# A change to a kernel

A Trainium2 kernel in raw Bass. Each change is traced through the code before it is run; then its result is given, and at the end why.

## The inputs

From the reference program:

~~~python
kernel_name = 'mk_xattn_ffn_d2_seqx_r8_8b9961'
~~~

The reference program's inputs, by name, type and shape:

~~~text
x: float32 [32, 64, 512]
ctx_4096: float32 [32, 64, 512]
mask_1x1xSxS2_ff0: float32 [1, 1, 64, 64]
L0_xattn_Wq_w: float32 [512, 512]
L0_xattn_Wq_b: float32 [512]
L0_xattn_Wk_w: float32 [512, 512]
L0_xattn_Wk_b: float32 [512]
L0_xattn_fn_w: float32 [512]
L0_xattn_qn_w: float32 [512]
L0_xattn_kn_w: float32 [512]
L0_ffn_c1_w: float32 [16, 512]
L0_ffn_c2_w: float32 [1792, 16]
L0_ffn_w1: float32 [1792, 512]
L0_ffn_w2t: float32 [1792, 512]
L1_xattn_Wq: float32 [4096, 512]
L1_xattn_Wk: float32 [1024, 512]
L1_xattn_Wv: float32 [1024, 512]
L1_xattn_Wo: float32 [512, 4096]
L1_xattn_q_norm_w: float32 [128]
L1_xattn_k_norm_w: float32 [128]
L1_ffn_weight: float32 [512, 512]
L1_ffn_bias: float32 [512]
L1_ffn_centroids: float32 [64, 512]
L1_ffn_assignments: int32 [512]
~~~

## The kernel

This version passes the check below. Parts that the changes do not touch are left out, as marked.

~~~python
from contextlib import ExitStack
import numpy as np
import concourse.bass as bass
from concourse import mybir
F32 = mybir.dt.float32
F32R = mybir.dt.float32r
BF16 = mybir.dt.bfloat16
I32 = mybir.dt.int32
ALU = mybir.AluOpType
ACT = mybir.ActivationFunctionType
AX = mybir.AxisListType
P = 128
D = 512
KD = D // P
ROWS = 2048
S = 64
CHUNK = 512
TPC = CHUNK // P
NCH = ROWS // CHUNK
# ... lines 20 to 22 left out
QC = 448
# ... lines 24 to 28 left out
H = 32
KVH = 8
HD = 128
G = H // KVH
# ... lines 33 to 37 left out
def split_mm(pe, out, a_hi, a_lo, b_hi, b_lo, first, last):
    pe.matmul(out, a_hi, b_hi, start=first, stop=False)
    pe.matmul(out, a_lo, b_hi, start=False, stop=False)
    return pe.matmul(out, a_hi, b_lo, start=False, stop=last)
class Prep:
    def __init__(self, nc, ctx, mem):
        self.m = mem
        sem = lambda n: ctx.enter_context(nc.semaphore(n))
        self.var = sem("ln_var_steps")
        self.rstd, self.norm, self.ps = sem("ln_rstd"), sem("ln_norm"), sem("xT_ps")
        self.hi, self.lo = sem("xT_hi_done"), sem("xT_lo_done")
    def dve_stats(self, dve, p, cn):
        m = self.m
        for t in range(TPC):
            ins = dve.bn_stats(m.ln_st[:, t, :], m.x[:, bass.ts(cn * TPC + t, D)])
        ins.then_inc(self.var, 1)
        dve.wait_ge(self.var, 3 * p + 1)
        dve.memset(m.ln_ve[:, :], LN_EPS)
        for t in range(TPC):
            ins = dve.bn_aggr(m.ln_mv[:, t, :], m.ln_st[:, t, :])
        ins.then_inc(self.var, 1)
        dve.wait_ge(self.var, 3 * p + 2)
        dve.tensor_scalar(m.ln_ve[:, :], m.ln_mv[:, :, 1], LN_EPS, None, ALU.add).then_inc(self.var, 1)
    def pool_rstd(self, pool, p):
        m = self.m
        pool.wait_ge(self.var, 3 * p + 3)
        pool.tensor_tensor(m.ln_rs[:, :], m.ln_ve[:, :], m.neg_half[:, 0:TPC], ALU.pow).then_inc(self.rstd, 1)
    def dve_norm(self, dve, p, cn):
        m = self.m
        dve.wait_ge(self.rstd, p + 1)
        for t in range(TPC):
# ... lines 69 to 92 stand in the diff
    m = Mem()
    sb = lambda n, s, d=F32: ctx.enter_context(nc.sbuf_tensor(n, s, d))
    m.x = sb("x_res", [P, NT * D])
    m.xT_hi, m.xT_lo = sb("xT_hi", [P, KD, CHUNK], F32R), sb("xT_lo", [P, KD, CHUNK], F32R)
# ... lines 97 to 99 left out
    m.neg_half = sb("neg_half", [P, TPC * G])
# ... lines 101 to 103 left out
    m.bank = [ctx.enter_context(nc.psum_tensor(f"bank{i}", [P, 512], F32)) for i in range(8)]
    return m
def stage_l0_attention(nc, m, prep, fw, a):
    with ExitStack() as ctx:
        sb = lambda n, s, d=F32: ctx.enter_context(nc.sbuf_tensor("a0_" + n, s, d))
        sem = lambda n: ctx.enter_context(nc.semaphore("a0_" + n))
        bq_bank, bk_bank, bxT, bcT, bqT, bkT, b_s, b_att = m.bank
# ... lines 111 to 118 left out
        fnw, wqk = sb("fnw", [P, D]), sb("wqk", [P, D])
# ... lines 120 to 123 left out
        xT_hi, cT_hi, qT_hi, kT_hi = (m.xT_hi[:, :, n * P:(n + 1) * P] for n in range(4))
        xT_lo, cT_lo, qT_lo, kT_lo = (m.xT_lo[:, :, n * P:(n + 1) * P] for n in range(4))
        qb, kb, kw, sq = sb("qb", [P, D]), sb("kb", [P, D]), sb("kw", [P, D]), sb("sq", [P, D])
        prob = sb("prob", [P, P])
# ... lines 128 to 131 left out
        qrs = sb("qrs", [P, 1])
# ... lines 133 to 140 left out
        s_xT, s_cT, s_xTh, s_cTh, s_cTl = sem("xT_ps"), sem("cT_ps"), sem("xT_hi_ok"), sem("cT_hi_ok"), sem("xcT_ok")
# ... lines 142 to 144 left out
        s_qT, s_kT, s_qTh, s_kTh, s_kTl = sem("qT_ps"), sem("kT_ps"), sem("qT_hi_ok"), sem("kT_hi_ok"), sem("qkT_ok")
        s_s, s_nmx, s_p, s_rden = sem("s_ps"), sem("scores_max_steps"), sem("prob_ok"), sem("rden_ok")
# ... lines 147 to 150 left out
        def run(body, tail=None):
            def go(eng):
                body(0, first=True)
                with eng.Fori(1, NT - 2) as n:
                    body(n)
                body(NT - 2, ahead=False)
                body(NT - 1, ahead=False, project=False)
                if tail:
                    tail(NT - 1)
            return go
# ... lines 161 to 179 left out
        def _(pool):
# ... lines 181 to 191 left out
            def normalise(n):
                pool.wait_ge(xc_in, (n + 1) * 32)
                pool.tensor_tensor(cw, craw[:, bass.ts(n % 2, D)], fnw[:, :], ALU.mult).then_inc(s_cw, 1)
# ... lines 195 to 198 left out
            def features_lo(n):
                pool.wait_ge(s_f, n + 1)
                pool.tensor_tensor(f_lo[:, bass.ts(n % RING, D)], f, f_hi[:, bass.ts(n % RING, D)],
                                   ALU.subtract).then_inc(s_fl, 1)
            def project_qk(n):
                pool.wait_ge(s_kb, n + 1)
                pool.tensor_tensor(kw[:, :], kb[:, :], wqk[:, :], ALU.mult).then_inc(s_kw, 1)
                pool.wait_ge(s_qkve, n + 1)
                pool.tensor_tensor(qkrs[:, :], qkve[:, :], m.neg_half[:, 0:2], ALU.pow).then_inc(s_qkrs, 1)
            def body(n, first=False, ahead=True, project=True):
                if ahead:
                    normalise(n + 2)
                if project:
                    project_qk(n + 1)
                if project and not ahead:
                    prep.pool_rstd(pool, 0)
                if ahead:
                    features_lo(n + 2)
                pool.wait_ge(w1h_ok, n + 1)
                pool.tensor_tensor(fw.w1_lo[:, bass.ts(n, QC)], w1_raw[:, :], fw.w1_hi[:, bass.ts(n, QC)],
                                   ALU.subtract).then_inc(w1l_ok, 1)
                if project and not ahead:
                    split_c1_c2()
# ... lines 222 to 226 left out
            def split_c1_c2():
                pool.wait_ge(ch_ok, 2)
                pool.tensor_tensor(fw.c1_lo[:, :, :], fw.c1_raw[:, :, :], fw.c1_hi[:, :, :], ALU.subtract).then_inc(cl_ok, 1)
                pool.wait_ge(cl_ok, 1)
                pool.tensor_tensor(fw.c2st[64:96, :], fw.c2_raw[64:96, :], fw.c2st[64:96, :], ALU.subtract).then_inc(cl_ok, 1)
# ... lines 232 to 234 left out
        def _(act):
# ... lines 236 to 240 left out
            act.dma_start(wqk[:, :], a.l0_knw.partition_broadcast(P)).then_inc(const_in, 16)
            act.dma_start(w1_raw[:, :], a.w1[:, 0:QC]).then_inc(w1_in, 16)
            def normalise(n):
# ... lines 244 to 248 left out
                act.activation(f_hi[:, bass.ts(n % RING, D)], cw, ACT.Copy, scale=crs[:, :]).then_inc(s_f, 1)
# ... lines 250 to 260 left out
            def scale_keys(n):
                act.wait_ge(s_kw, n + 1)
                act.wait_ge(s_qkrs, n + 1)
                act.activation(kn, kw[:, :], ACT.Copy, scale=qkrs[:, 1:2]).then_inc(s_kn, 1)
            def qk_T(n):
                act.wait_ge(s_qT, n + 1)
                act.copy(qT_hi[:, :, :], blk(bqT)).then_inc(s_qTh, 1)
                act.wait_ge(s_kT, n + 1)
                act.copy(kT_hi[:, :, :], blk(bkT)).then_inc(s_kTh, 1)
            def body(n, first=False, ahead=True, project=True):
                if ahead:
                    normalise(n + 2)
                if project:
                    squares(n + 1)
                act.wait_ge(s_nmx, n * 2 + 2)
                act.activation(prob[:, :], prob[:, :], ACT.Exp, bias=nmx[:, :], accum_out=den[:, :]).then_inc(s_p, 1)
                if not first:
                    act.wait_ge(w1l_ok, n)
                    act.dma_start(w1_raw[:, :], a.w1[:, bass.ts(n, QC)]).then_inc(w1_in, 16)
                if ahead:
                    rows_T(n + 2)
                if project:
                    scale_keys(n + 1)
                if ahead:
                    features_T(n + 2)
                if project:
                    qk_T(n + 1)
                else:
                    prep.act_hi(act, 0, m.bank[2:6])
                act.wait_ge(s_pT, n + 1)
                act.copy(pT_hi[:, :], b_pT).then_inc(s_pTh, 1)
                act.wait_ge(w1_in, (n + 1) * 16)
                act.copy(fw.w1_hi[:, bass.ts(n, QC)], w1_raw[:, :]).then_inc(w1h_ok, 1)
                if project and not ahead:
                    act.wait_ge(c_in, 96)
                    act.copy(fw.c1_hi[:, :, :], fw.c1_raw[:, :, :]).then_inc(ch_ok, 1)
                    act.copy(fw.c2st[:, :], fw.c2_raw[0:RK3, :]).then_inc(ch_ok, 1)
# ... lines 298 to 311 left out
        def _(dve):
            def normalise(n):
# ... lines 314 to 320 left out
                dve.tensor_scalar(ve[:, :], mv[:, 1:2], LN_EPS, None, ALU.add).then_inc(s_ve, 1)
                dve.wait_ge(s_css, n + 1)
                dve.tensor_scalar(cve[:, :], css[:, :], 1.0 / D, L0_EPS, ALU.mult, ALU.add).then_inc(s_cve, 1)
                dve.wait_ge(s_rs, n + 1)
                dve.tensor_scalar(xn, xt, mv[:, 0:1], rs[:, :], ALU.subtract, ALU.mult).then_inc(s_xn, 1)
            def rows_T(n):
# ... lines 327 to 329 left out
                dve.tensor_tensor(cT_lo[:, :, :], blk(bcT), cT_hi[:, :, :], ALU.subtract).then_inc(s_cTl, 1)
# ... lines 331 to 348 left out
            def body(n, first=False, ahead=True, project=True):
                if ahead:
                    normalise(n + 2)
                if project:
                    biases(n + 1)
                dve.wait_ge(s_s, n + 1)
                dve.scalar_tensor_tensor(prob[:, :], b_s[:, 0:P], qrs[:, :], off[:, :], ALU.mult, ALU.add).then_inc(s_nmx, 1)
                dve.wait_ge(s_nmx, n * 2 + 1)
                dve.tensor_reduce(nmx[:, :], prob[:, :], AX.X, ALU.max, negate=True).then_inc(s_nmx, 1)
                if project:
                    mean_squares(n + 1)
                if not first:
                    attended(n - 1)
                if ahead:
                    rows_T(n + 2)
                if not first:
                    dve.wait_ge(s_x, n)
                dve.wait_ge(s_p, n + 1)
                dve.reciprocal(rden[:, :], den[:, :]).then_inc(s_rden, 1)
                if project:
                    dve.wait_ge(s_qkrs, n + 2)
                    dve.tensor_copy(qrs[:, :], qkrs[:, 0:1])
                    if not ahead:
                        prep.dve_stats(dve, 0, 0)
                    qk_T(n + 1)
                    if not ahead:
                        prep.dve_norm(dve, 0, 0)
                else:
                    prep.dve_lo(dve, 0, m.bank[2:6])
                dve.wait_ge(s_pTh, n + 1)
                dve.tensor_tensor(pT_lo[:, :], b_pT, pT_hi[:, :], ALU.subtract).then_inc(s_pTl, 1)
# ... lines 380 to 401 left out
        def _(pe):
# ... lines 403 to 436 left out
            def body(n, first=False, ahead=True, project=True):
                if project:
                    project_qk(n + 1)
                pe.wait_ge(s_kTl, n + 1)
                if not first:
                    pe.wait_ge(s_pTl, n)
                for k in range(KD):
                    ins = split_mm(pe, b_s[:, 0:P], qT_hi[:, k, :], qT_lo[:, k, :], kT_hi[:, k, :], kT_lo[:, k, :],
                                   k == 0, k == KD - 1)
                ins.then_inc(s_s, 1)
                if ahead:
                    rows_T(n + 2)
                if not first:
                    attend(n - 1)
                if project:
                    q_T(n + 1)
                else:
                    prep.pe_transpose(pe, 0, m.bank[2:6])
                pe.wait_ge(s_p, n + 1)
                pe.transpose(b_pT, prob[:, :], m.ident[:, :]).then_inc(s_pT, 1)
                if project:
                    k_T(n + 1)
# ... lines 459 to 466 left out
def stage_sparse_ffn(nc, m, prep, fw, a):
    with ExitStack() as ctx:
        sb = lambda n, s, d=F32: ctx.enter_context(nc.sbuf_tensor("f0_" + n, s, d))
        sem = lambda n: ctx.enter_context(nc.semaphore("f0_" + n))
        bank = m.bank
        i_banks, h_banks, hT_banks, o_banks = bank[0:2], bank[2:4], bank[4:6], bank[6:8]
        low_bank = bank[7]
        prep_banks = [bank[0], bank[1], bank[4], bank[5]]
# ... lines 475 to 479 left out
        PW = NI * D // NP
# ... lines 481 to 498 left out
        def _(sp):
# ... lines 500 to 503 left out
            sp.wait_ge(prep.ps, (NCH + 1) * KD)
            sp.dma_start(m.xln[:, :, :], a.l1_wq[0]).then_inc(m.next_in, 16)
        @block.gpsimd
        def _(pool):
# ... lines 508 to 511 left out
            def rank_marks(n, q):
                pool.wait_ge(s_eq, n * NQ + q + 1)
                pool.tensor_tensor(rank[q % 2][:, :].rearrange("p (b s) -> p b s", s=SPARSE),
                                   eq[q % 2][:, :].rearrange("p (b s) -> p b s", s=SPARSE),
                                   desc[:, :].unsqueeze(1).broadcast_to([P, BPQ, SPARSE]), ALU.mult).then_inc(s_rank, 1)
            def split_w2(n):
                cols = slice(n * PW, (n + 1) * PW)
                pool.wait_ge(wh_ok, n + 1)
                pool.tensor_tensor(w2_lo[:, cols], raw[n % 2], w2_hi[:, cols], ALU.subtract).then_inc(wl_ok, 1)
# ... lines 521 to 559 left out
        def _(dve):
            blocks = lambda ap: ap.rearrange("p (b s) -> p b s", s=SPARSE)
            def find_max(n, q):
# ... lines 563 to 565 left out
                dve.tensor_reduce(bmax[q % 2][:, :], inter, AX.X, ALU.max).then_inc(s_max, 1)
# ... lines 567 to 570 left out
            def select(n, q):
# ... lines 572 to 574 left out
                dve.tensor_reduce(rmax[q % 2][:, :], rk, AX.X, ALU.max).then_inc(s_rmax, 1)
# ... lines 576 to 580 left out
                dve.scalar_tensor_tensor(h[:, q * QC:(q + 1) * QC], h_banks[q % 2][:, 0:QC], 0.0, rank[q % 2][:, :],
                                         ALU.max, ALU.mult).then_inc(s_hm, 1)
            def hidden_lo(n, g):
                w = TG[g].stop - TG[g].start
                dve.wait_ge(s_hTh, n * NQ + g + 1)
                dve.tensor_tensor(hT_lo[:, TG[g], :], hT_banks[g % 2][:, 0:w * P].rearrange("p (j s) -> p j s", s=P),
                                  hT_hi[:, TG[g], :], ALU.subtract).then_inc(s_hTl, 1)
            def add_out(n, odd):
                dve.wait_ge(s_o, n + 1)
                xt = m.x[:, bass.ts(n, D)]
                dve.tensor_tensor(xt, o_banks[odd][:, :], xt, ALU.add).then_inc(s_x, 1)
            def chunk(c, first=False):
                dve.wait_ge(s_lowh, c + 1)
                dve.tensor_tensor(low[32:64, :], low_bank[32:64, :], low[32:64, :], ALU.subtract).then_inc(s_lowl, 1)
# ... lines 595 to 618 left out
        def _(pe):
# ... lines 620 to 627 left out
            def out_rows(n, g, odd, free=True, split=False):
# ... lines 629 to 633 left out
                for j in range(TG[g].start, TG[g].stop):
                    cols = slice(j * D, (j + 1) * D)
# ... lines 636 to 639 left out
            def block_scores(c, t, n, q, before, first):
                cols = slice(q * QC, (q + 1) * QC)
# ... lines 642 to 645 left out
                pe.matmul(i_banks[q % 2][:, 0:QC], low[:, t * P:(t + 1) * P], c2st[:, cols], start=True, stop=True).then_inc(s_i, 1)
            def hidden(n, q, t, before):
                rows, cols = slice(t * P, (t + 1) * P), slice(q * QC, (q + 1) * QC)
# ... lines 649 to 654 left out
            def chunk(c, first=False):
                for k in range(KD):
                    ins = split_mm(pe, low_bank[0:RK3, :], c1_hi[:, k, :], c1_lo[:, k, :], m.xT_hi[:, k, :], m.xT_lo[:, k, :],
                                   k == 0, k == KD - 1)
                ins.then_inc(s_low, 1)
                for t in range(TPC):
# ... lines 661 to 673 left out
                    if t == TPC - 1:
                        pe.wait_ge(s_eq, (n + 1) * NQ)
                        pe.wait_ge(s_hTl, n * NQ)
                        prep.pe_transpose(pe, c + 1, prep_banks)
                    if before:
                        out_rows(n - 1, NQ - 1, **old)
                prep.wait_ready(pe, c + 1)
                pe.wait_ge(s_x, (c + 1) * TPC - 2)
            chunk(0, first=True)
            with pe.Fori(1, NCH) as c:
# ... lines 684 to 689 left out
def stage_l1_attention(nc, m, prep, a):
    p0 = NCH
    with ExitStack() as ctx:
        sb = lambda n, s, d=F32: ctx.enter_context(nc.sbuf_tensor("a1_" + n, s, d))
        sem = lambda n: ctx.enter_context(nc.semaphore("a1_" + n))
        bank = m.bank
        q_raw, kv_raw, o_raw = sb("q_raw", [P, KD, G * HD]), sb("kv_raw", [P, KD, 2 * HD]), sb("o_raw", [P, G, D])
        wq_hi, wq_lo = sb("wq_hi", [P, KD, G * HD], F32R), sb("wq_lo", [P, KD, G * HD], F32R)
        wkv_hi, wkv_lo = sb("wkv_hi", [P, KD, 2 * HD], F32R), sb("wkv_lo", [P, KD, 2 * HD], F32R)
        wo_hi, wo_lo = sb("wo_hi", [P, G, D], F32R), sb("wo_lo", [P, G, D], F32R)
        craw = sb("craw", [P, KD, CHUNK])
        cT_hi, cT_lo = sb("cT_hi", [P, KD, CHUNK], F32R), sb("cT_lo", [P, KD, CHUNK], F32R)
        qT_hi, qT_lo = sb("qT_hi", [P, G, CHUNK], F32R), sb("qT_lo", [P, G, CHUNK], F32R)
# ... lines 703 to 709 stand in the diff
        oT_hi, oT_lo = sb("oT_hi", [P, TPC, G * P], F32R), sb("oT_lo", [P, TPC, G * P], F32R)
        mask, wqk, knw = sb("mask", [P, P]), sb("wqk", [P, 1]), sb("knw", [P, 1])
        kss, kve, krs = sb("kss", [P, TPC]), sb("kve", [P, TPC]), sb("krs", [P, TPC])
        qss, qve, qrs = sb("qss", [P, TPC * G]), sb("qve", [P, TPC * G]), sb("qrs", [P, TPC * G])
        nmx, den, rden = sb("nmx", [P, TPC * G]), sb("den", [P, TPC * G]), sb("rden", [P, TPC * G])
# ... lines 715 to 717 left out
        woh_ok, wol_ok, s_cTh, s_cTl = sem("wo_hi_ok"), sem("wo_ok"), sem("cT_hi_ok"), sem("cT_ok")
        s_kv, s_kvact, s_vl, s_kve, s_krs, s_kn = (sem("kv_ps"), sem("kv_act"), sem("v_ok"), sem("kve_ok"),
                                                   sem("krs_ok"), sem("kn_ok"))
        s_kT, s_kTh, s_kTl = sem("kT_ps"), sem("kT_hi_ok"), sem("kT_ok")
# ... lines 722 to 739 stand in the diff
                sp.dma_start(q_raw[:, :, :], a.l1_wq[n % KVH]).then_inc(q_in, 16)
                sp.dma_start(kv_raw[:, :, :], a.l1_wkv[n % KVH]).then_inc(kv_in, 16)
            sp.dma_start(kv_raw[:, :, :], a.l1_wkv[0]).then_inc(kv_in, 16)
            sp.dma_start(q_raw[:, :, :], a.l1_wq[1]).then_inc(q_in, 16)
            sp.dma_start(o_raw[:, :, :], a.l1_wo[0]).then_inc(o_in, 16)
            sp.dma_start(wqk[:, :], a.l1_qnw).then_inc(const_in, 16)
            sp.dma_start(knw[:, :], a.l1_knw).then_inc(const_in, 16)
            sp.wait_ge(mask_ok, 1)
            sp.dma_start(mask[0:S, 0:S], a.mask).then_inc(const_in, 16)
            sp.dma_start(mask[S:P, S:P], a.mask).then_inc(const_in, 16)
            sp.wait_ge(wkvl_ok, 1)
            sp.dma_start(kv_raw[:, :, :], a.l1_wkv[1]).then_inc(kv_in, 16)
            with sp.Fori(1, NIT) as i:
# ... lines 753 to 756 left out
                sp.dma_start(o_raw[:, :, :], a.l1_wo[i % KVH]).then_inc(o_in, 16)
        @block.gpsimd
        def _(pool):
            def split_kv(n):
                pool.wait_ge(wkvh_ok, n + 1)
                pool.tensor_tensor(wkv_lo[:, :, :], kv_raw[:, :, :], wkv_hi[:, :, :], ALU.subtract).then_inc(wkvl_ok, 1)
            def split_q(n):
                pool.wait_ge(wqh_ok, n + KD)
                pool.tensor_tensor(wq_lo[:, :, :], q_raw[:, :, :], wq_hi[:, :, :], ALU.subtract).then_inc(wql_ok, 1)
            def split_o(n):
                pool.wait_ge(woh_ok, n + 1)
                pool.tensor_tensor(wo_lo[:, :, :], o_raw[:, :, :], wo_hi[:, :, :], ALU.subtract).then_inc(wol_ok, 1)
            def split_ctx(c):
                pool.wait_ge(s_cTh, c + 1)
                pool.tensor_tensor(cT_lo[:, :, :], craw[:, :, :], cT_hi[:, :, :], ALU.subtract).then_inc(s_cTl, 1)
            def roots(n):
                pool.wait_ge(s_kve, n + 1)
# ... lines 774 to 789 stand in the diff
                    roots(i + 1)
            pool.memset(mask[:, :], OFF).then_inc(mask_ok, 1)
            split_ctx(0)
            split_kv(0)
# ... lines 794 to 806 stand in the diff
                act.wait_ge(kv_in, (n + 1) * 16)
                act.copy(wkv_hi[:, :, :], kv_raw[:, :, :]).then_inc(wkvh_ok, 1)
            def split_q(n):
                act.wait_ge(q_in, n * 16)
                act.copy(wq_hi[:, :, :], q_raw[:, :, :]).then_inc(wqh_ok, 1)
            def split_o(n):
                act.wait_ge(o_in, (n + 1) * 16)
                act.wait_ge(s_x, n * TPC + 1)
                act.copy(wo_hi[:, :, :], o_raw[:, :, :]).then_inc(woh_ok, 1)
            def split_ctx(c):
                act.wait_ge(c_in, (c + 1) * 16)
                act.copy(cT_hi[:, :, :], craw[:, :, :]).then_inc(s_cTh, 1)
            def query(n, j):
                act.wait_ge(s_q, n * G + j + 1)
                act.copy(qT_hi[:, j, :], q_banks[j][:, :])
                act.activation(q2[:, j, :], q_banks[j][:, :], ACT.Square).then_inc(s_qact, 1)
            def keys_values(n):
                for b in range(2):
# ... lines 825 to 827 left out
                    for u in range(2):
                        ins = act.activation(kn[:, 2 * b + u, :], kv[:, u, 0:HD], ACT.Square,
                                             accum_out=kss[:, 2 * b + u:2 * b + u + 1])
# ... lines 831 to 839 stand in the diff
                                         accum_out=den[:, t * G + j:t * G + j + 1])
                ins.then_inc(s_e, 1)
            def probs_T(i, t):
                act.wait_ge(s_pT, i * TPC + t + 1)
                act.copy(pT_hi[t % 2][:, :], pT_banks[t % 2][:, :]).then_inc(s_pTh, 1)
# ... lines 845 to 862 stand in the diff
                    query(i + 1, 2)
                probs_T(i, 0)
                probs_T(i, 1)
                if more:
                    query(i + 1, 3)
                    split_q(i + 2)
                outputs(i, 0)
                outputs(i, 1)
                probs_T(i, 2)
                probs_T(i, 3)
                if more:
                    act.wait_ge(s_kv, (i + 2) * 2)
                    split_kv(i + 2)
                outputs(i, 2)
                outputs(i, 3)
                if more:
                    keys_values(i + 1)
# ... lines 880 to 885 stand in the diff
                act.copy(wq_hi[:, k, :], m.xln[:, k, :]).then_inc(wqh_ok, 1)
            split_ctx(0)
            split_kv(0)
            for j in range(G):
                query(0, j)
            split_q(1)
            act.wait_ge(s_kv, 2)
            split_kv(1)
# ... lines 894 to 908 stand in the diff
                dve.wait_ge(s_o, i * TPC + t + 1)
                xt = m.x[:, bass.ts(c * TPC + t, D)]
                dve.tensor_tensor(xt, o_banks[t % 2][:, :], xt, ALU.add).then_inc(s_x, 1)
            def query(n, j):
                dve.wait_ge(s_qact, n * G + j + 1)
                dve.tensor_tensor(qT_lo[:, j, :], q_banks[j][:, :], qT_hi[:, j, :], ALU.subtract).then_inc(s_ql, 1)
            def query_sums(n):
                for t in range(TPC):
                    dve.wait_ge(s_qss, n * TPC + t + 1)
                    ins = dve.tensor_reduce(qss[:, t * G:(t + 1) * G],
                                            sq_banks[t][:, :].rearrange("p (j f) -> p j f", j=G), AX.X, ALU.add)
                ins.then_inc(s_qsum, 1)
                dve.wait_ge(s_qsum, n + 1)
                dve.tensor_scalar(qve[:, :], qss[:, :], HD * L1_EPS, None, ALU.add).then_inc(s_qve, 1)
            def values(n):
                for b in range(2):
                    dve.wait_ge(s_kvact, n * 2 + b + 1)
                    kv = kv_banks[b][:, :].rearrange("p (t w) -> p t w", t=2)
                    dve.tensor_tensor(v_lo[:, 2 * b:2 * b + 2, :], kv[:, :, HD:], v_hi[:, 2 * b:2 * b + 2, :],
                                      ALU.subtract).then_inc(s_vl, 1)
                dve.tensor_scalar(kve[:, :], kss[:, :], 1.0 / HD, L1_EPS, ALU.mult, ALU.add).then_inc(s_kve, 1)
            def keys(n):
                dve.wait_ge(s_krs, n + 1)
                for t in range(TPC):
                    ins = dve.tensor_scalar(kn[:, t, :], kv_banks[t // 2][:, (t % 2) * 2 * HD:(t % 2) * 2 * HD + HD],
                                            krs[:, t:t + 1], None, ALU.mult)
# ... lines 935 to 952 stand in the diff
            def probs_T(i, t):
                dve.wait_ge(s_pTh, i * TPC + t + 1)
                dve.tensor_tensor(pT_lo[t % 2][:, :], pT_banks[t % 2][:, :], pT_hi[t % 2][:, :],
                                  ALU.subtract).then_inc(s_pTl, 1)
            def outputs(i, t):
# ... lines 958 to 972 stand in the diff
                denominators(i, 1)
                if more:
                    query(i + 1, 0)
                denominators(i, 2)
                if more:
                    query(i + 1, 1)
                denominators(i, 3)
                if more:
                    query(i + 1, 2)
                probs_T(i, 0)
# ... lines 983 to 992 stand in the diff
                outputs(i, 3)
                if more:
                    values(i + 1)
                add_out(c, i, 0)
                if more:
                    keys(i + 1)
                add_out(c, i, 1)
                if more:
                    keys_T(i + 1)
                add_out(c, i, 2)
                add_out(c, i, 3)
            dve.memset(nmx[:, :], 0.0).then_inc(s_x, 1)
            for k in range(KD):
                dve.wait_ge(wqh_ok, k + 1)
                ins = dve.tensor_tensor(wq_lo[:, k, :], m.xln[:, k, :], wq_hi[:, k, :], ALU.subtract)
            ins.then_inc(wql_ok, 1)
            dve.wait_ge(const_in, 64)
            dve.tensor_tensor(wqk[:, :], wqk[:, :], knw[:, :], ALU.mult).then_inc(wqk_ok, 1)
            dve.wait_ge(wqk_ok, 1)
            for j in range(G):
                query(0, j)
            query_sums(0)
# ... lines 1015 to 1036 stand in the diff
            def keys_values(n):
                pe.wait_ge(wkvl_ok, n + 1)
                pe.wait_ge(s_ql, n * G + 2)
                for t in range(TPC):
                    rows = slice(t * P, (t + 1) * P)
                    out = kv_banks[t // 2][:, (t % 2) * 2 * HD:(t % 2 + 1) * 2 * HD]
                    for k in range(KD):
                        ins = split_mm(pe, out, cT_hi[:, k, rows], cT_lo[:, k, rows], wkv_hi[:, k, :], wkv_lo[:, k, :],
# ... lines 1045 to 1047 left out
            def query_squares_T(n, first=False):
                pe.wait_ge(s_ql, (n + 1) * G)
                if not first:
                    pe.wait_ge(s_pTl, n * TPC)
                for t in range(TPC):
                    for j in range(G):
                        ins = pe.transpose(sq_banks[t][:, j * P:(j + 1) * P], q2[:, j, t * P:(t + 1) * P], m.ident[:, :])
                    ins.then_inc(s_qss, 1)
            def keys_T(n):
                pe.wait_ge(s_kn, n + 1)
# ... lines 1058 to 1079 stand in the diff
                ins.then_inc(s_pT, 1)
            def attend(i, t):
                pe.wait_ge(s_pTl, i * TPC + t + 1)
                if t == 0:
                    pe.wait_ge(s_vl, (i + 1) * 2)
# ... lines 1085 to 1091 stand in the diff
                if t == 0:
                    pe.wait_ge(wol_ok, i + 1)
                    if not last:
                        pe.wait_ge(s_qve, i + 2)
# ... lines 1096 to 1098 left out
                for j in range(G):
                    cols = slice(j * P, (j + 1) * P)
# ... lines 1101 to 1116 stand in the diff
                    query(i + 1, 3)
                attend(i, 0)
                attend(i, 1)
                probs_T(i, 2)
                probs_T(i, 3)
                if more:
                    if switch:
                        pe.wait_ge(s_cTl, c + 2)
                    keys_values(i + 1)
                    query_squares_T(i + 1)
                attend(i, 2)
                attend(i, 3)
                out_rows(i, 0, not more)
                out_rows(i, 1, not more)
                if more:
                    keys_T(i + 1)
                out_rows(i, 2, not more)
                out_rows(i, 3, not more)
            for j in range(G):
                query(0, j, first=True)
            pe.wait_ge(s_cTl, 1)
# ... lines 1138 to 1150 stand in the diff
        sem = lambda n: ctx.enter_context(nc.semaphore("f1_" + n))
        WF = NCL + D
        HF = WF // 2
# ... lines 1154 to 1169 left out
        xT_banks, a_banks, b_banks, cnt_bank, col_bank = m.bank[0:2], m.bank[2:4], m.bank[4:6], m.bank[6], m.bank[7]
# ... lines 1171 to 1175 left out
        s_l, s_d, s_nmx, s_e = sem("logits_ps"), sem("dense_ps"), sem("max_steps"), sem("exp_ok")
# ... lines 1177 to 1183 left out
        def run(eng, step):
            step(0, 0, first=True, early=True)
            step(1, 1, early=True)
            with eng.Fori(1, NT // 2 - 1) as pair:
                step(pair * 2, 0)
                step(pair * 2 + 1, 1)
            step(NT - 2, 0, left=1)
            step(NT - 1, 1, left=0)
        @block.sync
        def _(sp):
# ... lines 1194 to 1197 left out
            with sp.Fori(0, DVE_TILES) as n:
# ... lines 1199 to 1202 left out
        def _(pool):
# ... lines 1204 to 1206 left out
            def add_bias(n, e):
                pool.wait_ge(s_gated, n + 1)
                dn = dense[:, bass.ts(n, D)]
                pool.tensor_tensor(dn, dn, bias_row[e][:, :], ALU.add).then_inc(s_dense, 1)
# ... lines 1211 to 1227 left out
            with pool.Fori(0, POOL_TILES) as n:
                dn, xt = dense[:, bass.ts(n + DVE_TILES, D)], m.x[:, bass.ts(n + DVE_TILES, D)]
                pool.tensor_tensor(dn, dn, col_sel[:, :], ALU.mult).then_inc(s_out_p, 1)
                pool.wait_ge(s_out_p, n * 2 + 1)
                pool.tensor_tensor(xt, xt, dn, ALU.add).then_inc(s_out_p, 1)
        @block.scalar
        def _(act):
# ... lines 1235 to 1237 left out
            def exps(n, e):
                act.wait_ge(s_nmx, n * 2 + 2)
                act.activation(ex[e][:, :], a_banks[e][:, 0:NCL], ACT.Exp, scale=10.0, bias=nmx10[e][:, :],
                               accum_out=den[e][:, :]).then_inc(s_e, 1)
            def gate_rows(n, e, first=False):
# ... lines 1243 to 1249 left out
                act.activation(bias_row[e][:, :], bias[:, :], ACT.Copy, scale=row_sel[e][:, :]).then_inc(s_gated, 1)
# ... lines 1251 to 1267 left out
        def _(dve):
            def variance(n, e):
# ... lines 1270 to 1274 left out
                dve.tensor_scalar(ve[e][:, :], mv[e][:, 1:2], LN_EPS, None, ALU.add).then_inc(s_ve, 1)
            def normalise(n, e):
                dve.wait_ge(s_rs, n + 1)
                dve.tensor_scalar(xn[e][:, :], m.x[:, bass.ts(n, D)], mv[e][:, 0:1], rs[e][:, :],
                                  ALU.subtract, ALU.mult).then_inc(s_xn, 1)
            def rows_T(n, e):
                dve.wait_ge(s_xh, n + 1)
                dve.tensor_tensor(xT_lo[e][:, :, :], xT_banks[e][:, :].rearrange("p (k s) -> p k s", k=KD),
                                  xT_hi[e][:, :, :], ALU.subtract).then_inc(s_xl, 1)
            def largest(n, e):
                dve.wait_ge(s_l, n + 1)
                dve.tensor_reduce(nmx[e][:, :], a_banks[e][:, 0:NCL], AX.X, ALU.max, negate=True).then_inc(s_nmx, 1)
                dve.wait_ge(s_nmx, n * 2 + 1)
                dve.tensor_scalar(nmx10[e][:, :], nmx[e][:, :], 10.0, None, ALU.mult).then_inc(s_nmx, 1)
            def hits(n, e):
                dve.wait_ge(s_e, n + 1)
                dve.reciprocal(rden[e][:, :], den[e][:, :]).then_inc(s_hit, 1)
                dve.wait_ge(s_hit, n * 3 + 1)
                dve.tensor_scalar(hit[e][:, :], ex[e][:, :], rden[e][:, :], 0.01, ALU.mult, ALU.is_gt).then_inc(s_hit, 1)
                dve.wait_ge(s_hit, n * 3 + 2)
                dve.tensor_reduce(row_sel[e][:, :], hit[e][:, :], AX.X, ALU.max).then_inc(s_hit, 1)
# ... lines 1296 to 1312 left out
            for k in range(KD):
                dve.wait_ge(wh_ok, k + 1)
                dve.tensor_tensor(w_lo[:, k, :], w_raw[:, k, :], w_hi[:, k, :], ALU.subtract).then_inc(wl_ok, 1)
# ... lines 1316 to 1329 left out
            with dve.Fori(0, DVE_TILES) as n:
                dn, xt = dense[:, bass.ts(n, D)], m.x[:, bass.ts(n, D)]
                dve.tensor_tensor(dn, dn, col_sel[:, :], ALU.mult).then_inc(s_out, 1)
                dve.wait_ge(s_out, n * 2 + 1)
                dve.tensor_tensor(xt, xt, dn, ALU.add).then_inc(s_out, 1)
# ... lines 1335 to 1361 left out
def network(nc, a):
    with ExitStack() as ctx:
        m = persistent(nc, ctx)
        prep = Prep(nc, ctx, m)
# ... lines 1366 to 1420 left out
~~~

## The check

Each version is built for the chip and then run in the instruction-level simulator with its race detector on. The run must end, and the outputs must be finite and agree with the reference within bounds. A version can fail by a data race, a semaphore race, a deadlock, NaN or inf, wrong values, a read of memory that it has not written, or a refusal by the build. The simulator fills memory that was never written with NaN and refuses most reads of bytes that still belong to an earlier tile.

## Change 1, to the kernel above

~~~diff
--- before.py
+++ after.py
@@ -69,24 +69,24 @@
             ins = dve.tensor_scalar(m.xln[:, t, :], m.x[:, bass.ts(cn * TPC + t, D)], m.ln_mv[:, t, 0:1],
                                     m.ln_rs[:, t:t + 1], ALU.subtract, ALU.mult)
         ins.then_inc(self.norm, 1)
-    def pe_transpose(self, pe, p, banks):
+    def pe_transpose(self, pe, p, banks, ks=range(KD)):
         m = self.m
         pe.wait_ge(self.norm, p + 1)
-        for k in range(KD):
+        for k in ks:
             for t in range(TPC):
                 ins = pe.transpose(banks[k][:, t * P:(t + 1) * P], m.xln[:, t, k * P:(k + 1) * P], m.ident[:, :])
             ins.then_inc(self.ps, 1)
-    def act_hi(self, act, p, banks):
-        for k in range(KD):
+    def act_hi(self, act, p, banks, ks=range(KD)):
+        for k in ks:
             act.wait_ge(self.ps, p * KD + k + 1)
             act.copy(self.m.xT_hi[:, k, :], banks[k][:, :]).then_inc(self.hi, 1)
-    def dve_lo(self, dve, p, banks):
-        for k in range(KD):
+    def dve_lo(self, dve, p, banks, ks=range(KD)):
+        for k in ks:
             dve.wait_ge(self.hi, p * KD + k + 1)
             dve.tensor_tensor(self.m.xT_lo[:, k, :], banks[k][:, :], self.m.xT_hi[:, k, :],
                               ALU.subtract).then_inc(self.lo, 1)
-    def wait_ready(self, pe, p):
-        pe.wait_ge(self.lo, (p + 1) * KD)
+    def wait_ready(self, pe, p, k=KD - 1):
+        pe.wait_ge(self.lo, p * KD + k + 1)
 class Mem:
     pass
 def persistent(nc, ctx):
@@ -703,7 +703,7 @@
         q2 = sb("q2", [P, G, CHUNK])
         v_hi, v_lo = sb("v_hi", [P, TPC, HD], F32R), sb("v_lo", [P, TPC, HD], F32R)
         kn = sb("kn", [P, TPC, HD])
-        kT_hi, kT_lo = sb("kT_hi", [P, CHUNK], F32R), sb("kT_lo", [P, CHUNK], F32R)
+        kT = sb("kT", [P, TPC, 2, P], F32R)
         prob = sb("prob", [P, TPC, G * P])
         pT_hi = [sb(f"pT_hi{n}", [P, G * P], F32R) for n in range(2)]
         pT_lo = [sb(f"pT_lo{n}", [P, G * P], F32R) for n in range(2)]
@@ -722,18 +722,28 @@
         s_q, s_qact, s_ql, s_qss, s_qve, s_qrs = (sem("q_ps"), sem("q_act"), sem("q_ok"), sem("qss_ps"),
                                                   sem("qve_ok"), sem("qrs_ok"))
         s_qsum = sem("qsum_ok")
-        s_s, s_sS, s_nmx, s_e, s_rden, s_p = (sem("s_ps"), sem("scores_ok"), sem("nmx_ok"), sem("exp_ok"),
-                                              sem("rden_ok"), sem("prob_ok"))
+        s_s, s_sc, s_e, s_rden, s_p = (sem("s_ps"), sem("scores_steps"), sem("exp_ok"), sem("rden_ok"), sem("prob_ok"))
         s_pT, s_pTh, s_pTl = sem("pT_ps"), sem("pT_hi_ok"), sem("pT_ok")
         s_pv, s_oTh, s_oTl, s_o, s_x = sem("pv_ps"), sem("oT_hi_ok"), sem("oT_ok"), sem("o_ps"), sem("x_ok")
         block = ctx.enter_context(nc.Block())
-        s_banks = [bank[6], bank[7], bank[4], bank[5]]
+        s_banks = [bank[6:8], bank[4:6], bank[6:8], bank[4:6]]
         q_banks = [bank[2], bank[3], bank[0], bank[1]]
         sq_banks = [bank[0], bank[1], bank[6], bank[7]]
         kv_banks, kT_bank = [bank[2], bank[3]], bank[2]
         pT_banks, pv_banks, o_banks = [bank[6], bank[7]], [bank[4], bank[5]], [bank[0], bank[1]]
-        prep_banks = bank[0:4]
+        prep_banks = [bank[2], bank[3], bank[0], bank[1]]
         NIT = NCH * KVH
+        def run(eng, body, chunk_start=None):
+            with eng.Fori(0, NCH - 1) as c:
+                if chunk_start:
+                    chunk_start(c)
+                with eng.Fori(0, KVH - 2) as g:
+                    body(c, c * KVH + g)
+                body(c, c * KVH + KVH - 2, norm=True)
+                body(c, c * KVH + KVH - 1, switch=True)
+            with eng.Fori(0, KVH - 1) as g:
+                body(NCH - 1, g + (NIT - KVH))
+            body(NCH - 1, NIT - 1, more=False)
         @block.sync
         def _(sp):
             def load_qkv(n):
@@ -774,16 +784,17 @@
                 pool.tensor_tensor(krs[:, :], kve[:, :], m.neg_half[:, 0:TPC], ALU.pow).then_inc(s_krs, 1)
                 pool.wait_ge(s_qve, n + 1)
                 pool.tensor_tensor(qrs[:, :], qve[:, :], m.neg_half[:, :], ALU.pow).then_inc(s_qrs, 1)
-            def body(c, i, switch=False, more=True):
-                if switch:
-                    prep.pool_rstd(pool, p0 + c + 1)
-                    split_ctx(c + 1)
+            def body(c, i, norm=False, switch=False, more=True):
                 for t in range(TPC):
+                    if switch and t == 2:
+                        split_ctx(c + 1)
                     pool.wait_ge(s_rden, i * TPC + t + 1)
                     pt = prob[:, t, :].rearrange("p (j s) -> p j s", j=G)
                     pool.tensor_tensor(pt, pt, rden[:, t * G:(t + 1) * G].unsqueeze(2).broadcast_to([P, G, P]),
                                        ALU.mult).then_inc(s_p, 1)
                 split_o(i)
+                if norm:
+                    prep.pool_rstd(pool, p0 + c + 1)
                 if more:
                     split_q(i + 2)
                     split_kv(i + 2)
@@ -794,13 +805,7 @@
             roots(0)
             split_q(1)
             split_kv(1)
-            with pool.Fori(0, NCH - 1) as c:
-                with pool.Fori(0, KVH - 1) as g:
-                    body(c, c * KVH + g)
-                body(c, c * KVH + KVH - 1, switch=True)
-            with pool.Fori(0, KVH - 1) as g:
-                body(NCH - 1, g + (NIT - KVH))
-            body(NCH - 1, NIT - 1, more=False)
+            run(pool, body)
         @block.scalar
         def _(act):
             def split_kv(n):
@@ -831,9 +836,10 @@
                     ins.then_inc(s_kvact, 1)
             def keys_T(n):
                 act.wait_ge(s_kT, n + 1)
-                act.activation(kT_hi[:, :], kT_bank[:, :], ACT.Copy, scale=wqk[:, :]).then_inc(s_kTh, 1)
+                act.activation(kT[:, :, 0, :], kT_bank[:, :].rearrange("p (t s) -> p t s", t=TPC), ACT.Copy,
+                               scale=wqk[:, :]).then_inc(s_kTh, 1)
             def exps(i, t):
-                act.wait_ge(s_nmx, i * TPC + t + 1)
+                act.wait_ge(s_sc, (i * TPC + t) * 3 + 3)
                 for j in range(G):
                     pt = prob[:, t, j * P:(j + 1) * P]
                     ins = act.activation(pt, pt, ACT.Exp, bias=nmx[:, t * G + j:t * G + j + 1],
@@ -845,18 +851,20 @@
             def outputs(i, t):
                 act.wait_ge(s_pv, i * TPC + t + 1)
                 act.copy(oT_hi[:, t, :], pv_banks[t % 2][:, :]).then_inc(s_oTh, 1)
-            def body(c, i, switch=False, more=True):
+            def body(c, i, norm=False, switch=False, more=True):
+                split_o(i)
+                if switch:
+                    prep.act_hi(act, p0 + c + 1, prep_banks, range(0, 2))
+                exps(i, 0)
+                if switch:
+                    prep.act_hi(act, p0 + c + 1, prep_banks, range(2, KD))
+                exps(i, 1)
                 if switch:
                     split_ctx(c + 1)
-                split_o(i)
-                if switch:
-                    prep.act_hi(act, p0 + c + 1, prep_banks)
-                exps(i, 0)
-                exps(i, 1)
-                if more:
+                exps(i, 2)
+                if more:
+                    act.wait_ge(s_s, (i + 1) * TPC)
                     query(i + 1, 0)
-                exps(i, 2)
-                if more:
                     query(i + 1, 1)
                 exps(i, 3)
                 if more:
@@ -880,6 +888,9 @@
                     keys_T(i + 1)
             def load_ctx(c):
                 act.dma_start(craw[:, :, :], a.ctxT[c]).then_inc(c_in, 16)
+            def load_next_ctx(c):
+                act.wait_ge(s_cTl, c + 1)
+                load_ctx(c + 1)
             load_ctx(0)
             act.wait_ge(m.next_in, 16)
             for k in range(KD):
@@ -894,15 +905,7 @@
             keys_values(0)
             act.wait_ge(wqk_ok, 1)
             keys_T(0)
-            with act.Fori(0, NCH - 1) as c:
-                act.wait_ge(s_cTl, c + 1)
-                load_ctx(c + 1)
-                with act.Fori(0, KVH - 1) as g:
-                    body(c, c * KVH + g)
-                body(c, c * KVH + KVH - 1, switch=True)
-            with act.Fori(0, KVH - 1) as g:
-                body(NCH - 1, g + (NIT - KVH))
-            body(NCH - 1, NIT - 1, more=False)
+            run(act, body, load_next_ctx)
         @block.vector
         def _(dve):
             def add_out(c, i, t):
@@ -935,18 +938,19 @@
                 ins.then_inc(s_kn, 1)
             def keys_T(n):
                 dve.wait_ge(s_kTh, n + 1)
-                dve.scalar_tensor_tensor(kT_lo[:, :], kT_bank[:, :], wqk[:, :], kT_hi[:, :],
-                                         ALU.mult, ALU.subtract).then_inc(s_kTl, 1)
+                dve.scalar_tensor_tensor(kT[:, :, 1, :], kT_bank[:, :].rearrange("p (t s) -> p t s", t=TPC), wqk[:, :],
+                                         kT[:, :, 0, :], ALU.mult, ALU.subtract).then_inc(s_kTl, 1)
             def scores(i, t):
                 dve.wait_ge(s_s, i * TPC + t + 1)
-                for j in range(G):
-                    cols = slice(j * P, (j + 1) * P)
-                    ins = dve.scalar_tensor_tensor(prob[:, t, cols], s_banks[t][:, cols],
-                                                   qrs[:, t * G + j:t * G + j + 1], mask[:, :], ALU.mult, ALU.add)
-                ins.then_inc(s_sS, 1)
-                dve.wait_ge(s_sS, i * TPC + t + 1)
+                for h in range(2):
+                    for j in range(G):
+                        pt, col = prob[:, t, j * P:(j + 1) * P], (j % 2) * 2 * P + h * P
+                        ins = dve.scalar_tensor_tensor(pt, s_banks[t][j // 2][:, col:col + P], qrs[:, t * G + j:t * G + j + 1],
+                                                       pt if h else mask[:, :], ALU.mult, ALU.add)
+                    ins.then_inc(s_sc, 1)
+                    dve.wait_ge(s_sc, (i * TPC + t) * 3 + h + 1)
                 dve.tensor_reduce(nmx[:, t * G:(t + 1) * G], prob[:, t, :].rearrange("p (j s) -> p j s", j=G),
-                                  AX.X, ALU.max, negate=True).then_inc(s_nmx, 1)
+                                  AX.X, ALU.max, negate=True).then_inc(s_sc, 1)
             def denominators(i, t):
                 dve.wait_ge(s_e, i * TPC + t + 1)
                 dve.reciprocal(rden[:, t * G:(t + 1) * G], den[:, t * G:(t + 1) * G]).then_inc(s_rden, 1)
@@ -958,15 +962,14 @@
                 dve.wait_ge(s_oTh, i * TPC + t + 1)
                 dve.tensor_tensor(oT_lo[:, t, :], pv_banks[t % 2][:, :], oT_hi[:, t, :],
                                   ALU.subtract).then_inc(s_oTl, 1)
-            def body(c, i, switch=False, more=True):
-                if switch:
-                    prep.dve_stats(dve, p0 + c + 1, c + 1)
-                    prep.dve_norm(dve, p0 + c + 1, c + 1)
+            def body(c, i, norm=False, switch=False, more=True):
                 dve.wait_ge(s_qrs, i + 1)
                 scores(i, 0)
                 if switch:
-                    prep.dve_lo(dve, p0 + c + 1, prep_banks)
+                    prep.dve_lo(dve, p0 + c + 1, prep_banks, range(0, 2))
                 scores(i, 1)
+                if switch:
+                    prep.dve_lo(dve, p0 + c + 1, prep_banks, range(2, KD))
                 scores(i, 2)
                 denominators(i, 0)
                 scores(i, 3)
@@ -983,10 +986,14 @@
                 probs_T(i, 1)
                 if more:
                     query(i + 1, 3)
+                if norm:
+                    prep.dve_stats(dve, p0 + c + 1, c + 1)
                 outputs(i, 0)
                 outputs(i, 1)
                 probs_T(i, 2)
                 probs_T(i, 3)
+                if norm:
+                    prep.dve_norm(dve, p0 + c + 1, c + 1)
                 if more:
                     query_sums(i + 1)
                 outputs(i, 2)
@@ -1015,22 +1022,18 @@
             values(0)
             keys(0)
             keys_T(0)
-            with dve.Fori(0, NCH - 1) as c:
-                with dve.Fori(0, KVH - 1) as g:
-                    body(c, c * KVH + g)
-                body(c, c * KVH + KVH - 1, switch=True)
-            with dve.Fori(0, KVH - 1) as g:
-                body(NCH - 1, g + (NIT - KVH))
-            body(NCH - 1, NIT - 1, more=False)
+            run(dve, body)
         @block.tensor
         def _(pe):
-            def query(n, j, first=False):
+            def query(n, j, first=False, fresh=None):
                 if j == 0:
                     pe.wait_ge(wql_ok, n + 1)
                 if j == 2 and not first:
                     pe.wait_ge(s_x, (n - 1) * TPC + 1)
                 cols = slice(j * HD, (j + 1) * HD)
                 for k in range(KD):
+                    if fresh is not None:
+                        prep.wait_ready(pe, fresh, k)
                     ins = split_mm(pe, q_banks[j][:, :], wq_hi[:, k, cols], wq_lo[:, k, cols],
                                    m.xT_hi[:, k, :], m.xT_lo[:, k, :], k == 0, k == KD - 1)
                 ins.then_inc(s_q, 1)
@@ -1058,22 +1061,25 @@
                 for t in range(TPC):
                     ins = pe.transpose(kT_bank[:, t * P:(t + 1) * P], kn[:, t, :], m.ident[:, :])
                 ins.then_inc(s_kT, 1)
-            def scores(i):
-                pe.wait_ge(s_kTl, i + 1)
-                pe.wait_ge(s_ql, (i + 1) * G)
-                pe.wait_ge(s_qve, i + 1)
-                for t in range(TPC):
-                    rows = slice(t * P, (t + 1) * P)
-                    for j in range(G):
-                        ins = split_mm(pe, s_banks[t][:, j * P:(j + 1) * P], qT_hi[:, j, rows], qT_lo[:, j, rows],
-                                       kT_hi[:, rows], kT_lo[:, rows], True, True)
-                    ins.then_inc(s_s, 1)
+            def scores(i, t):
+                if t == 0:
+                    pe.wait_ge(s_kTl, i + 1)
+                    pe.wait_ge(s_ql, (i + 1) * G)
+                    pe.wait_ge(s_qve, i + 1)
+                if t >= 2:
+                    pe.wait_ge(s_sc, (i * TPC + t - 2) * 3 + 2)
+                rows = slice(t * P, (t + 1) * P)
+                for j in range(G):
+                    out = s_banks[t][j // 2][:, (j % 2) * 2 * P:(j % 2 + 1) * 2 * P]
+                    pe.matmul(out, qT_hi[:, j, rows], kT[:, t, :, :], start=True, stop=False)
+                    ins = pe.matmul(out[:, 0:P], qT_lo[:, j, rows], kT[:, t, 0, :], start=False, stop=True)
+                ins.then_inc(s_s, 1)
             def probs_T(i, t):
                 pe.wait_ge(s_p, i * TPC + t + 1)
                 if t >= 2:
                     pe.wait_ge(s_pTl, i * TPC + t - 1)
                 else:
-                    pe.wait_ge(s_sS, i * TPC + t + 1)
+                    pe.wait_ge(s_sc, (i * TPC + 2) * 3 + 2)
                 for j in range(G):
                     cols = slice(j * P, (j + 1) * P)
                     ins = pe.transpose(pT_banks[t % 2][:, cols], prob[:, t, cols], m.ident[:, :])
@@ -1085,7 +1091,7 @@
                 if t >= 2:
                     pe.wait_ge(s_oTl, i * TPC + t - 1)
                 else:
-                    pe.wait_ge(s_sS, i * TPC + t + 3)
+                    pe.wait_ge(s_sc, (i * TPC + 3) * 3 + 2)
                 split_mm(pe, pv_banks[t % 2][:, :], v_hi[:, t, :], v_lo[:, t, :], pT_hi[t % 2][:, :],
                          pT_lo[t % 2][:, :], True, True).then_inc(s_pv, 1)
             def out_rows(i, t, last):
@@ -1101,16 +1107,28 @@
                     ins = split_mm(pe, o_banks[t % 2][:, :], oT_hi[:, t, cols], oT_lo[:, t, cols],
                                    wo_hi[:, j, :], wo_lo[:, j, :], j == 0, j == G - 1)
                 ins.then_inc(s_o, 1)
-            def body(c, i, switch=False, more=True):
-                scores(i)
+            def body(c, i, norm=False, switch=False, more=True):
+                p = p0 + c + 1
+                scores(i, 0)
+                scores(i, 1)
                 if switch:
+                    prep.pe_transpose(pe, p, prep_banks, range(0, 2))
+                    scores(i, 2)
                     pe.wait_ge(s_x, i * TPC + 1)
-                    prep.pe_transpose(pe, p0 + c + 1, prep_banks)
-                    prep.wait_ready(pe, p0 + c + 1)
-                if more:
-                    query(i + 1, 0)
+                    prep.pe_transpose(pe, p, prep_banks, range(2, KD))
+                    scores(i, 3)
+                    query(i + 1, 0, fresh=p)
                     query(i + 1, 1)
                     query(i + 1, 2)
+                elif more:
+                    query(i + 1, 0)
+                    scores(i, 2)
+                    query(i + 1, 1)
+                    scores(i, 3)
+                    query(i + 1, 2)
+                else:
+                    scores(i, 2)
+                    scores(i, 3)
                 probs_T(i, 0)
                 probs_T(i, 1)
                 if more:
@@ -1138,13 +1156,7 @@
             keys_values(0)
             query_squares_T(0, first=True)
             keys_T(0)
-            with pe.Fori(0, NCH - 1) as c:
-                with pe.Fori(0, KVH - 1) as g:
-                    body(c, c * KVH + g)
-                body(c, c * KVH + KVH - 1, switch=True)
-            with pe.Fori(0, KVH - 1) as g:
-                body(NCH - 1, g + (NIT - KVH))
-            body(NCH - 1, NIT - 1, more=False)
+            run(pe, body)
 def stage_gated_ffn(nc, m, a):
     with ExitStack() as ctx:
         sb = lambda n, s, d=F32: ctx.enter_context(nc.sbuf_tensor("f1_" + n, s, d))
~~~

### Trace

1. Hunks, in order.
- Prep: `pe_transpose`, `act_hi` and `dve_lo` gain `ks`, and `wait_ready` gains `k`. Touches xln, xT_hi, xT_lo and the sems ps, hi, lo.
- `kT_hi/kT_lo` merge into `kT` [P,4,2,128] F32R.
- `s_sS` and `s_nmx` merge into `s_sc`, three increments per tile. `s_banks` becomes bank pairs 6-7, 4-5, 6-7, 4-5. `prep_banks` becomes 2,3,0,1. A shared `run` adds a `norm` trip.
- Pool: split_ctx moves to t==2, and pool_rstd moves to the norm trip.
- ACT: strided keys_T, new exps wait, split_o first, halved act_hi, new `s_s` wait before query 0, load_next_ctx.
- DVE: strided keys_T, two-pass scores, stats/norm moved to the norm trip, halved dve_lo.
- PE: `fresh` query, per-tile scores with 256-wide matmuls, new waits in probs_T and attend, reordered body.

2. Does `run` visit the same items? c=0: g=0..5 gives i=0..5, then 6 (norm) and 7 (switch). c=2: 16..21, 22, 23. Tail: g=0..6 gives 24..30, then 31 with more=False. All 32 items appear once, on all four engines. ACT calls `chunk_start(c)` at the old place.

3. Is the score arithmetic right? For j=0 the first matmul writes columns 0:256 of bank 6 with q_hi times [k_hi|k_lo], and the second adds q_lo times k_hi on 0:128. For j=1 the range is 256:512; j//2 sends j=2,3 to bank 7. The start of j=1 clears the written-bits of the whole bank, but j=0 has already had its accumulating matmul, and only bits are cleared, not data, as the Trainium skill says under PSUM. DVE reads `col = (j % 2) * 2 * P + h * P`: h=0 gives q·k_hi and h=1 gives q_hi·k_lo. Pass 0 computes s*qrs+mask, pass 1 adds s*qrs to `pt`. The three terms match the old split.

4. Columns 128:256 are last written with stop=False. Is that a fault? The same page says last_mm has no observable effect. How a builder check treats it is not shown.

5. Are the operands legal? `kT[:, t, :, :]` is 256 contiguous elements per partition; the output is 2-D [128,256], within one 2 KiB bank. Counts agree, though the ranks differ (3-D moving against 2-D out); no printed line shows a refusal on rank. The DVE STT has one PSUM tensor input and one SBUF input, and qrs is a pointer scalar. ACT and DVE write `kT[:, :, 0, :]` and `[:, :, 1, :]` with matching [P,4,128] views of bank 2. kT is as large as the two old tensors.

6. s_sc counts. i=0,t=0: passes reach 1 and 2, the reduce 3. DVE waits 1 before pass 1 rereads `pt`, and 2 before the reduce: the same-engine reads are guarded. exps waits 3. i=31,t=3: base 127*3=381, exps waits 384. Only DVE increments, in order.

7. Can PE overwrite scores not yet read? scores(i,2) reuses banks 6,7 and waits (i*4)*3+2, both passes of tile 0; scores(i,3) waits for tile 1. probs_T(i,0) and (i,1) write 6 and 7 and wait (i*4+2)*3+2, so tile 2 is read. attend(i,0) and (i,1) write 4 and 5 after tile 3's two passes. The other new tenant order is closed too: scores(i,0) enters 6,7 after `s_qve >= i+1`, when query_sums has read sq banks 6,7. Entry into 4,5 follows out_rows(i-1,3), whose exact wait is left out; the old scores used banks 4,5 at the same place after it.

8. scores(i,2) and (3) now run after query(i+1,0), so does ACT overwrite qT_hi while PE reads it? Before `query(i + 1, 0)` ACT has `act.wait_ge(s_s, (i + 1) * TPC)`, which for i=0 is 4, all score tiles done. DVE writes qT_lo only after s_qact, which follows that wait. kT is rewritten by keys_T(i+1) after s_kT from a later PE instruction.

9. Query banks in a usual trip: query(i+1,0) writes bank 2 after s_kTl i+1. query 1 writes bank 3, whose key reader finished before s_kn. query 2 writes bank 0 after s_x i*4+1; s_x starts with the memset's 1, so this means every add of i-1 is done.

10. Switch trip, i=7, p=5. Transposes k=0,1 go to banks 2,3, free as in step 9. k=2,3 go to banks 0,1 after `s_x >= 29`. ACT overwrites xT_hi[k] after ps 21+k, which comes after the last queries of chunk c in PE order. query(8,0,fresh=5) waits lo 21,22,23,24 as k advances; its first write to bank 2 follows the DVE read of prep bank 2. By query 1, lo has reached 24, so banks 3,0,1 are free too.

11. The moved norm, i=6. dve_stats reads x rows of chunk 1, while add_out touches chunk 0. dve_norm writes xln: its readers at c=0 were the startup weight split (ACT, known through wqh_ok, and DVE itself), and at c>0 the transposes seen through ps, hi, and DVE's own wait on hi. PE waits `norm >= p+1` in the next trip. ln_rs, ln_ve and ln_mv stay ordered by var and rstd.

12. Does the norm trip deadlock? DVE waits rstd after probs_T(6,3). Pool reaches pool_rstd after its four rden tiles and split_o(6). Those need denominators, which DVE issued earlier, and woh_ok, which ACT issues at the start of its body. var comes from dve_stats, before outputs(6,0). dve_stats follows query(7,3), which needs only ACT probs_T(6,0..1) and pool's t=0,1. No cycle.

13. Does the switch trip deadlock? ACT act_hi(0,1) needs PE transposes 0,1, which need norm (done) and scores 0,1. DVE dve_lo(0,1) follows, then scores 1. PE scores 2 needs DVE tile 0. Transposes 2,3 follow, then ACT act_hi(2,3), whose preceding exps 0 needs only tile 0. scores 3 needs DVE tile 1, which comes before DVE waits hi 2,3. Pool's split_ctx at t==2 needs ACT split_ctx after exps(1), whose nmx comes from tile 1. PE wants s_cTl c+2 only after probs_T(i,3). It closes.

14. The context split: ACT overwrites cT_hi after having waited s_kv for item i in the previous body, so PE's reads of the old cT are over. Pool writes cT_lo after s_cTh. craw is reloaded only after s_cTl c+1.

15. Usual trip liveness: ACT waits all of s_s after exps 2. PE scores 3 needs DVE tile 1, and between lie query 1 and the s_wait on tile 0. DVE denominators(0) needs only exps 0. The final trip takes the plain scores 2,3 branch, and ACT skips the query wait.

16. Weighing: no fault found. The riskiest new access is ACT's write of qT_hi while score tiles are delayed, closed by `act.wait_ge(s_s, (i + 1) * TPC)`. The remaining doubt is builder treatment of the 3-D moving operand and the unstopped half group. The forecast is a pass.

Verdict before the run: it passes the check (chance of passing: 85 in 100).

### Result

The version passed the check.

## Why change 1 passed

A near version failed with a data race:

~~~text
RaceCondition: Single-core race (core 0)
WRITE(a1_qT_hi) without proper synchronization with prior op READ(a1_qT_hi) which is PE instruction #2897, but this WRITE is only synchronized with PE instructions through #2896.
Prior Instruction I-5085 :  PE Matmult wait:S[a1_scores_steps]>=R[PE_tmp_5082] out=[dt.float32@bank6_set:[[512, 128], [1, 256]]] in=[dt.float32r@a1_kT_set+512:[[1024, 128], [1, 256]], dt.float32r@a1_qT_hi_set+256:[[2048, 128], [1, 128]]] start_tensor_calc=True stop_tensor_calc=False tile_size=(128, 128) tile_position=(0, 0) 
[cut]
~~~

From that version to this one:

~~~diff
--- before.py
+++ after.py
@@ -862,8 +862,8 @@
                 if switch:
                     split_ctx(c + 1)
-                if more:
+                exps(i, 2)
+                if more:
+                    act.wait_ge(s_s, (i + 1) * TPC)
                     query(i + 1, 0)
-                exps(i, 2)
-                if more:
                     query(i + 1, 1)
                 exps(i, 3)
~~~

In every trip but the switch trips and the last, the score change moves `scores(i, 2)` behind `query(i + 1, 0)` and `scores(i, 3)` behind `query(i + 1, 1)` on PE. They still read `qT_hi`, while ACT's `query(i + 1, 0)` rewrites `qT_hi[:, 0, :]`. ACT's own wait on `s_q` covers PE only through the last matmul of query 0, and the next PE instruction is the first matmul of `scores(i, 2)`. `act.wait_ge(s_s, (i + 1) * TPC)` holds ACT until all four score tiles of item i are complete. DVE's `qT_lo` write waits `s_qact`, so it follows the same line.

The near version has no such wait and issues that query before `exps(i, 2)`; the preceding `exps(i, 1)` vouches for tile 1 at most. Its message fits exactly: the unprotected read is PE #2897, covered only through #2896. That read waits on `a1_scores_steps`, writes bank6 and reads `a1_qT_hi_set+256` with `a1_kT_set+512`, which is tile 2, j = 0. The message does not print the writer; it is likely ACT's `act.copy(qT_hi[:, j, :], q_banks[j][:, :])` with j = 0. The rule comes from the message and the code: a write needs a wait that covers the latest read of those bytes by each other engine.

On a chip. No chip run of this version is shown, and a pass in the simulator leaves that open.

The trace in hindsight. The forecast was right. Step 8 decided it: it named this hazard and the line that closes it.
Step 12 is false in "which needs only ACT probs_T(6,0..1) and pool's t=0,1". ACT reaches query(7,3) only after exps(6,0..3), `s_s` at (6+1)*4 = 28 and queries (7,0..2) as well. These precede the new norm work, so no cycle appears.
Step 7 rested partly on left-out lines for banks 4 and 5. A printed line closes it: `pe.wait_ge(s_kTl, i + 1)`, since DVE issues keys_T(i) after outputs(i-1,3).
The run settles the doubts of steps 4 and 5 for build and simulator: the half group with stop=False and the 3-D moving operand were accepted.

To carry over. When reads of a buffer are moved behind the next item's producer on one engine, check that a wait of the engine overwriting the buffer covers those reads, directly or through another engine; its wait on the producer's semaphore covers only what was issued up to that producer.
